# A change to a kernel

A Trainium2 kernel in Tile. Each change is traced through the code before it is run; then its result is given, and at the end why.

## The inputs

From the reference program:

~~~python
kernel_name = 'mk_seq_postln_d2_jaxref_r8_3eb1c5'
~~~

The reference program's inputs, by name, type and shape:

~~~text
L0_attn_x: float32 [16, 256, 128]
L0_attn_norm_scale: float32 [128]
L0_attn_wq: float32 [128, 16, 64]
L0_attn_wk: float32 [128, 16, 64]
L0_attn_wv: float32 [128, 16, 64]
L0_attn_w_out: float32 [16, 64, 128]
L0_attn_b_out: float32 [128]
L0_ffn_router_w: float32 [128, 8]
L0_ffn_router_b: float32 [8]
L0_ffn_sw1: float32 [128, 256]
L0_ffn_sb1: float32 [256]
L0_ffn_sw2: float32 [256, 128]
L0_ffn_sb2: float32 [128]
L0_ffn_rw1: float32 [8, 128, 256]
L0_ffn_rb1: float32 [8, 256]
L0_ffn_rw2: float32 [8, 256, 128]
L0_ffn_rb2: float32 [8, 128]
L1_attn_Wqkv: float32 [384, 128]
L1_attn_Wproj: float32 [128, 128]
L1_attn_bproj: float32 [128]
L1_ffn_router_w: float32 [8, 128]
L1_ffn_w1: float32 [8, 512, 128]
L1_ffn_w2: float32 [8, 128, 512]
~~~

## The kernel

This version passes the check below. Parts that the changes do not touch are left out, as marked.

~~~python
# ... lines 1 to 4 stand in the diff
from concourse.bass import ts
from concourse.masks import make_identity
from concourse._compat import with_exitstack
FP = mybir.dt.float32
AF = mybir.ActivationFunctionType
ALU = mybir.AluOpType
AX = mybir.AxisListType
PSUM = bass.MemoryType.PSUM
P = 128
D = 128
NTOK = 16 * 256
GT = 512
NG = NTOK // GT
NC = GT // P
NE = 8
NE0 = 9
HC0 = 2
HC1 = 4
# ... lines 23 to 29 stand in the diff
    ctx: ExitStack,
    tc: tile.TileContext,
    x,
    nscale,
    wq,
    wk,
    wv,
    wout,
    bout,
    rw0,
    rb0,
    w1_0,
    b1_0,
# ... lines 43 to 51 left out
):
# ... lines 53 to 55 left out
    const = ctx.enter_context(tc.tile_pool(name="const", bufs=1))
    sb = ctx.enter_context(tc.tile_pool(name="sb", bufs=2))
    sm = ctx.enter_context(tc.tile_pool(name="sm", bufs=2))
    ps_s = ctx.enter_context(tc.tile_pool(name="ps_s", bufs=2, space=PSUM))
    ps_t = ctx.enter_context(tc.tile_pool(name="ps_t", bufs=2, space=PSUM))
    ps_m = ctx.enter_context(tc.tile_pool(name="ps_m", bufs=2, space=PSUM))
    xg = []
    for g in range(NG):
        xg.append(const.tile([P, NC, D], FP, tag=f"x{g}", name=f"x{g}"))
    def load_x(g):
        nc.sync.dma_start(out=xg[g].rearrange("p (b c) d -> p b (c d)", b=2), in_=grouped(x, g))
    def loaded(name, shape, src):
        t = const.tile(shape, FP, tag=name, name=name)
# ... lines 69 to 72 left out
    wq_s = loaded("wq", [P, NP * P], wq)
    wk_s = loaded("wk", [P, NP * P], wk)
    wv_s = loaded("wv", [P, NP * P], wv)
    load_x(1)
    wout_s = loaded("wout", [P, NP, D], wout.rearrange("(c p) d -> p c d", p=P))
    bout_s = loaded("bout", [P, D], bout.partition_broadcast(P))
    for g in range(2, NG):
# ... lines 80 to 83 left out
    b1_0s = loaded("b1_0", [P, NE0, HC0], b1_0.rearrange("p (e c) -> p e c", c=HC0))
    w2_0s = loaded("w2_0", [P, HC0, D], w2_0[NE].rearrange("(c p) d -> p c d", p=P))
    b2_0s = loaded("b2_0", [NE0, D], b2_0)
# ... lines 87 to 90 left out
    ident = const.tile([P, P], FP, tag="ident", name="ident")
    make_identity(nc, ident)
    mhalf = const.tile([P, NC], FP, tag="mhalf", name="mhalf")
    nc.gpsimd.memset(mhalf, -0.5)
    before = const.tile([P, NE, NE], FP, tag="before", name="before")
    nc.gpsimd.memset(before, 0.0)
    for e in range(1, NE):
        nc.gpsimd.memset(before[:, e, 0:e], 1.0)
    earlier = const.tile([P, P], FP, tag="earlier", name="earlier")
    nc.gpsimd.memset(earlier, 1.0)
    nc.gpsimd.affine_select(
        earlier, earlier, pattern=[[1, P]], compare_op=ALU.is_gt, fill=0.0, base=0, channel_multiplier=-1
    )
    ones = const.tile([P, P], FP, tag="ones", name="ones")
    nc.gpsimd.memset(ones, 1.0)
    upto = const.tile([P, NE, NE], FP, tag="upto", name="upto")
    nc.gpsimd.memset(upto, 0.0)
    for e in range(NE):
        nc.gpsimd.memset(upto[:, e, 0 : e + 1], 1.0)
    CS = [NC * len(w) for w in WAVES]
    NTS = [2 * c + 7 for c in CS]
    CM, NTM = max(CS), max(NTS)
    count = const.tile([P, NTM], FP, tag="count", name="count")
    nc.gpsimd.iota(count, pattern=[[1, NTM]], base=0, channel_multiplier=0, allow_small_or_imprecise_dtypes=True)
    count128 = const.tile([P, CM], FP, tag="count128", name="count128")
# ... lines 116 to 121 stand in the diff
        nc.sync.dma_start(
            out=rows[layer][w].rearrange("(t p) d -> p t d", p=P),
            in_=clear.unsqueeze(1).to_broadcast([P, NTS[w], D]),
        )
    def rsqrt(var, scale, eps, tag):
        v = sm.tile([P, NC], FP, tag=f"{tag}_v", name=f"{tag}_v")
        nc.vector.tensor_scalar(v, var, scale, eps, ALU.mult, ALU.add)
        r = sm.tile([P, NC], FP, tag=f"{tag}_r", name=f"{tag}_r")
        nc.gpsimd.tensor_tensor(r, v, mhalf, ALU.pow)
        return r
    def layernorm(y, o, tag="ln"):
        st = sm.tile([P, NC, 6], FP, tag=f"{tag}_st", name="ln_st")
        mv = sm.tile([P, NC, 2], FP, tag=f"{tag}_mv", name="ln_mv")
        for c in range(NC):
            nc.vector.bn_stats(st[:, c, :], y[:, c, :])
        for c in range(NC):
            nc.vector.bn_aggr(mv[:, c, :], st[:, c, :])
        r = rsqrt(mv[:, :, 1], 1.0, 1e-5, tag)
        for c in range(NC):
            nc.vector.tensor_scalar(
                o[:, c, :], y[:, c, :], mv[:, c, 0:1], r[:, c : c + 1], ALU.subtract, ALU.mult
            )
    def transposed(src):
        t = ps_t.tile([P, GT], FP, tag="t", name="t_x")
        for c in range(NC):
            nc.tensor.transpose(t[:, ts(c, P)], src[:, c, :], ident)
        return t
# ... lines 149 to 155 stand in the diff
            sq = sb.tile([P, D], FP, tag="sq", name=f"sq{g}_{c}", bufs=1)
            nc.scalar.activation(sq, xg[g][:, c, :], AF.Square, accum_out=ss[:, c : c + 1])
        r = rsqrt(ss, 1.0 / D, 1e-6, "rms")
        xn = sb.tile([P, NC, D], FP, tag="xn", name=f"xn{g}", bufs=1)
        for c in range(NC):
            nc.vector.tensor_scalar(xn[:, c, :], xg[g][:, c, :], r[:, c : c + 1], None, ALU.mult)
        nc.gpsimd.tensor_tensor(xg[g], xg[g], bout_s.unsqueeze(1).to_broadcast([P, NC, D]), ALU.add)
        return xn
    def turned(g, xn):
        t = transposed(xn)
        hT[g] = sb.tile([P, GT], FP, tag="hT", name=f"hT{g}")
        nc.vector.tensor_scalar(hT[g], t, nscale_s, None, ALU.mult)
    def queries(g, p):
        pq = ps_m.tile([P, GT], FP, tag="m", name=f"pq{g}_{p}")
        nc.tensor.matmul(pq, wq_s[:, ts(p, P)], hT[g], start=True, stop=True)
        qT[g, p] = sb.tile([P, GT], FP, tag="qT", name=f"qT{g}_{p}")
        nc.scalar.activation(qT[g, p], pq, AF.Copy, scale=DH**-0.5)
    def keys(g, p):
        pk = ps_m.tile([P, GT], FP, tag="m", name=f"pk{g}_{p}")
        nc.tensor.matmul(pk, wk_s[:, ts(p, P)], hT[g], start=True, stop=True)
        kT[g, p] = sb.tile([P, GT], FP, tag="kT", name=f"kT{g}_{p}")
        nc.vector.tensor_copy(kT[g, p], pk)
    def values(g, half, c):
        pv = ps_m.tile([P, 512], FP, tag="m", name=f"pv{g}_{half}_{c}")
        nc.tensor.matmul(pv, hT[g][:, ts(c, P)], wv_s[:, ts(half, 512)], start=True, stop=True)
        vs[g, half, c] = sb.tile([P, 512], FP, tag="v", name=f"v{g}_{half}_{c}", bufs=9)
        nc.scalar.copy(vs[g, half, c], pv)
    def scores(u):
        g, p, b = UNITS[u]
        sc[u] = ps_s.tile([P, 2, 2, 256], FP, tag="s", name=f"s{u}")
        for qc in range(2):
            for j in range(2):
                part = slice(j * DH, (j + 1) * DH)
                nc.tensor.matmul(
                    sc[u][:, j, qc, :],
                    qT[g, p][part, b * 256 + qc * P : b * 256 + (qc + 1) * P],
                    kT[g, p][part, ts(b, 256)],
# ... lines 193 to 216 stand in the diff
        for i in range(4):
            nc.gpsimd.tensor_scalar(pr[u][:, i, :], pr[u][:, i, :], rs[:, i : i + 1], 1.0, ALU.mult, ALU.mult)
    def turn(u):
        pT[u] = []
        for j in range(2):
            t = ps_t.tile([P, 2, 256], FP, tag="t", name=f"t{u}_{j}")
            for kc in range(2):
                for qc in range(2):
                    nc.tensor.transpose(t[:, kc, ts(qc, P)], pr[u][:, 2 * j + qc, ts(kc, P)], ident)
            s = sb.tile([P, 2, 256], FP, tag="pT", name=f"pT{u}_{j}", bufs=4)
            if j == 0:
                nc.vector.tensor_copy(s, t)
            else:
                nc.scalar.copy(s, t)
            pT[u].append(s)
    def attended(u):
        g, p, b = UNITS[u]
        if b == 0:
            oT[g, p] = sb.tile([P, GT], FP, tag="oT", name=f"oT{g}_{p}", bufs=6)
        po = ps_m.tile([P, 256], FP, tag="m", name=f"po{u}")
        for kc in range(2):
            for j in range(2):
                h = (2 * p + j) % 8
                nc.tensor.matmul(
                    po[j * DH : (j + 1) * DH, :],
                    vs[g, p // 4, 2 * b + kc][:, ts(h, DH)],
                    pT[u][j][:, kc, :],
                    start=(kc == 0),
                    stop=(kc == 1),
                )
        nc.scalar.copy(oT[g, p][:, ts(b, 256)], po)
    def project(g, half):
        py = ps_m.tile([P, NC, D], FP, tag="m", name=f"py{g}_{half}")
        ps = range(half * NP // 2, (half + 1) * NP // 2)
        for c in range(NC):
            for p in ps:
                nc.tensor.matmul(
                    py[:, c, :], oT[g, p][:, ts(c, P)], wout_s[:, p, :], start=(p == ps[0]), stop=(p == ps[-1])
                )
        if half == 0:
# ... lines 257 to 262 stand in the diff
        nc.scalar.copy(s, t)
        return s
    class Routing:
        pass
    def logits(xT, rw, rb, lg):
        pl = ps_m.tile([P, NC, NE], FP, tag="m", name="pl")
        for c in range(NC):
            nc.tensor.matmul(pl[:, c, :], xT[:, ts(c, P)], rw, start=True, stop=True)
        if rb is None:
# ... lines 272 to 304 stand in the diff
        s = small([P, C + 1, NE], "sums")
        nc.vector.memset(s[:, 0, :], 0.0)
        m = small([P, C, NE], "mask")
# ... lines 308 to 322 stand in the diff
            cmp,
            n[:, C, :].unsqueeze(2).to_broadcast(wide),
            count128[:, 0:C].unsqueeze(1).to_broadcast(wide),
            ALU.is_gt,
        )
        t = small([P, NE], "t")
        nc.vector.tensor_reduce(t, cmp, AX.X, ALU.add)
        up = small([P, NE, NE], "up")
        nc.vector.tensor_tensor(up, upto, t.unsqueeze(1).to_broadcast([P, NE, NE]), ALU.mult)
        incl = small([P, NE], "incl")
        nc.vector.tensor_reduce(incl, up, AX.X, ALU.add)
        base = small([P, NE], "base")
        nc.vector.tensor_tensor(base, incl, t, ALU.subtract)
        nc.vector.tensor_scalar(base, base, float(P), None, ALU.mult)
        at = small([P, C, NE], "at")
        nc.vector.tensor_tensor(at, n[:, 0:C, :], base.unsqueeze(1).to_broadcast([P, C, NE]), ALU.add)
        wide = [P, 2, C, NE]
        pm = small(wide, "pm")
        nc.vector.tensor_tensor(pm, first, at.unsqueeze(1).to_broadcast(wide), ALU.mult)
        pos = small([P, 2, C], "pos")
# ... lines 343 to 349 stand in the diff
            cmp2, incl.unsqueeze(1).to_broadcast(wide), count[:, 0:NT].unsqueeze(2).to_broadcast(wide), ALU.is_le
        )
        ef = small([P, NT], "ef")
        nc.vector.tensor_reduce(ef, cmp2, AX.X, ALU.add)
        nc.vector.tensor_scalar(ef, ef, float(NE - 1), None, ALU.min)
        r.expert = small([P, NT], f"ei{layer}", I32, 2)
        nc.vector.tensor_copy(r.expert, ef)
        gm = small([P, 2, C, NE], "pm")
# ... lines 358 to 364 stand in the diff
                ef.unsqueeze(2).to_broadcast(wide),
                count[:, 0:NE].unsqueeze(1).to_broadcast(wide),
                ALU.is_equal,
            )
            r.bias = small([P, NT, HC0], "bias", FP, 2)
            for c in range(HC0):
# ... lines 371 to 384 stand in the diff
                    in_=xg[WAVES[w][c // NC]][:, c % NC, :],
                    in_offset=None,
# ... lines 387 to 403 stand in the diff
        nh = hidden // P
        w1, w2 = (w1_0, w2_0) if layer == 0 else (w1_1, w2_1)
        w1 = w1.rearrange("e d h -> (e d) h")
        w2 = w2.rearrange("e h d -> (e h) d")
        NT = NTS[w]
        def load(t0):
            n = min(NT, t0 + QT) - t0
            xq = sb.tile([P, QT, D], FP, tag="xq", name="xq")
            nc.sync.dma_start(
                out=xq[:, 0:n, :],
                in_=rows[layer][w][t0 * P : (t0 + n) * P, :].rearrange("(t p) d -> p t d", p=P),
            )
            wts = []
            for t in range(t0, t0 + n):
                e = nc.values_load(
                    r.expert[0:1, t : t + 1],
                    engines=[mybir.EngineType.SP],
                    min_val=0,
                    max_val=NE - 1,
                    skip_runtime_bounds_check_because="the minimum with the last expert's number was taken",
                )
                if layer == 0:
                    both = sb.tile([P, 4, P], FP, tag="w", name="w_0", bufs=8)
                    wa, wb = both[:, 0:2], both[:, 2:4]
                else:
                    wa = sb.tile([P, 4, P], FP, tag="w", name="wa", bufs=8)
                    wb = sb.tile([P, 4, P], FP, tag="w", name="wb", bufs=8)
                nc.sync.dma_start(out=wa.rearrange("p c h -> p (c h)"), in_=w1[bass.ds(e * P, P), :])
                nc.sync.dma_start(
                    out=wb, in_=w2[bass.ds(e * hidden, hidden), :].rearrange("(c p) d -> p c d", p=P)
                )
                wts.append((wa, wb))
            return t0, n, xq, wts
        def turn_rows(t0, n, xq, wts):
            px = ps_t.tile([P, QT, P], FP, tag="t", name="px")
            for q in range(n):
                nc.tensor.transpose(px[:, q, :], xq[:, q, :], ident)
            xT = sb.tile([P, QT, P], FP, tag="xqT", name="xqT")
            nc.scalar.copy(xT[:, 0:n, :], px[:, 0:n, :])
            return t0, n, xT, wts
        def up(t0, n, xT, wts):
            per = 4 // nh
            hs = []
            for q0 in range(0, n, per):
                qs = range(q0, min(n, q0 + per))
                ph = ps_m.tile([P, per, nh, P], FP, tag="m", name="ph")
                h = sb.tile([P, per, nh, P], FP, tag="h", name="h", bufs=5)
                for q in qs:
                    for c in range(nh):
# ... lines 453 to 468 stand in the diff
        def down(t0, n, hs, wts):
            po = ps_m.tile([P, QT, D], FP, tag="m", name="po_e")
            for q in range(n):
                for c in range(nh):
                    nc.tensor.matmul(
                        po[:, q, :], hs[q][:, c, :], wts[q][1][:, c, :], start=(c == 0), stop=(c == nh - 1)
                    )
            y = sb.tile([P, QT, D], FP, tag="yq", name="yq")
            nc.vector.tensor_copy(y[:, 0:n, :], po[:, 0:n, :])
            nc.sync.dma_start(
# ... lines 479 to 526 stand in the diff
            pq = ps_m.tile([P, 3, D], FP, tag="m", name="pqkv")
            nc.tensor.matmul(pq, xT[:, ts(c, P)], wqkv_s, start=True, stop=True)
# ... lines 529 to 535 stand in the diff
            q = qk[:, c, 0].rearrange("p (h d) -> p h d", d=DH1).unsqueeze(2).to_broadcast(full)
# ... lines 537 to 556 stand in the diff
            if c < NC:
                full = [P, NH1, DH1, NH1]
                a = sc1[:, c].unsqueeze(2).to_broadcast(full)
                v = vv[:, c].rearrange("p (d g) -> p d g", g=NH1).unsqueeze(1).to_broadcast(full)
# ... lines 561 to 708 stand in the diff
    from concourse.bass_utils import run_bass_kernel_spmd
    a = {name: np.asarray(v) for name, v in inputs.items()}
    rows = a["L1_attn_Wqkv"].reshape(NH1, 3, DH1, D)
    wqkv = np.concatenate(
        [
            rows[:, 0].reshape(D, D),
            rows[:, 1].reshape(D, D),
            rows[:, 2].transpose(1, 0, 2).reshape(D, D),
        ]
    ).T
    b1 = np.concatenate([a["L0_ffn_rb1"], a["L0_ffn_sb1"][None]])
    arrays = {
        "x": a["L0_attn_x"].reshape(NTOK, D),
        "nscale": a["L0_attn_norm_scale"].reshape(D, 1),
        "wq": a["L0_attn_wq"].reshape(D, NP * P),
        "wk": a["L0_attn_wk"].reshape(D, NP * P),
        "wv": a["L0_attn_wv"].reshape(D, NP * P),
        "wout": a["L0_attn_w_out"].reshape(NP * P, D),
# ... lines 727 to 730 left out
        "b1_0": b1.reshape(NE0 * HC0, P).T,
# ... lines 732 to 742 left out
    for name, v in arrays.items():
        v = np.ascontiguousarray(v)
        given[f"in_{name}_dram"] = v
        args.append(
            nc.dram_tensor(f"in_{name}_dram", v.shape, mybir.dt.from_np(v.dtype), kind="ExternalInput").ap()
        )
    args.append(nc.dram_tensor("out_dram", (NTOK, D), FP, kind="ExternalOutput").ap())
# ... lines 750 to 753 left out
~~~

## The check

Each version is built for the chip and then run in the instruction-level simulator with its race detector on. The run must end, and the outputs must be finite and agree with the reference within bounds. A version can fail by a data race, a semaphore race, a deadlock, NaN or inf, wrong values, a read of memory that it has not written, or a refusal by the build. The simulator fills memory that was never written with NaN and refuses most reads of bytes that still belong to an earlier tile. Tile gives a tile its slot at its first write; tiles of one tag take their slots in the order in which the code first writes them, while other ready work may be reordered; a deadlock over slots is found when the kernel is built.

## Change 1, to the kernel above

~~~diff
--- before.py
+++ after.py
@@ -1,4 +1,4 @@
-from contextlib import ExitStack, nullcontext
+from contextlib import ExitStack
 import concourse.bass as bass
 import concourse.tile as tile
 from concourse import mybir
@@ -23,7 +23,7 @@
 NP = 8
 DH = 64
 NH1, DH1 = 16, 8
-WAVES = ((0, 1), (2, 3), (4, 5), (6, 7))
+WAVES = ((0,), (1, 2), (3, 4), (5, 6), (7,))
 I32 = mybir.dt.int32
 @with_exitstack
 def two_layers(
@@ -116,6 +116,7 @@
     nc.gpsimd.iota(count128, pattern=[[P, CM]], base=0, channel_multiplier=0, allow_small_or_imprecise_dtypes=True)
     clear = const.tile([P, D], FP, tag="clear", name="clear")
     nc.gpsimd.memset(clear, 0.0)
+    apart = const.tile([P, 1], FP, tag="apart", name="apart")
     rows = [[tc.dram_tile([n * P, D], FP, name=f"rows{i}_{w}") for w, n in enumerate(NTS)] for i in range(2)]
     outs = [[tc.dram_tile([n * P, D], FP, name=f"outs{i}_{w}") for w, n in enumerate(NTS)] for i in range(2)]
     def cleared(layer, w):
@@ -149,7 +150,7 @@
     LAG = 3
     UNITS = [(g, p, b) for g in range(NG) for p in range(NP) for b in range(2)]
     hT, qT, kT, vs, oT = {}, {}, {}, {}, {}
-    sc, pr, su, pT, ya = {}, {}, {}, {}, {}
+    sc, nm, pr, su, pT, ya = {}, {}, {}, {}, {}, {}
     def normalised(g):
         ss = sm.tile([P, NC], FP, tag="ss", name=f"ss{g}")
         for c in range(NC):
@@ -193,24 +194,22 @@
                     start=True,
                     stop=True,
                 )
-    order = {"exp": None, "gelu": None}
-    def behind(other):
-        return tc.issue_after(order[other].ins) if order[other] is not None else nullcontext()
+    def maxima(u):
+        nm[u] = sm.tile([P, 4], FP, tag="nm", name=f"nm{u}", bufs=4)
+        s = sc[u].rearrange("p j q k -> p (j q) k")
+        nc.vector.tensor_reduce(nm[u], s, AX.X, ALU.max, negate=True)
     def exponentials(u):
-        nm = sm.tile([P, 4], FP, tag="nm", name=f"nm{u}", bufs=4)
         s = sc[u].rearrange("p j q k -> p (j q) k")
-        nc.vector.tensor_reduce(nm, s, AX.X, ALU.max, negate=True)
         pr[u] = sb.tile([P, 4, 256], FP, tag="pr", name=f"pr{u}", bufs=LAG + 2)
         su[u] = sm.tile([P, 4], FP, tag="su", name=f"su{u}", bufs=4)
         for i in range(4):
-            with behind("gelu"):
-                order["exp"] = nc.scalar.activation(
-                    pr[u][:, i, :],
-                    s[:, i, :],
-                    AF.Exp,
-                    bias=nm[:, i : i + 1],
-                    accum_out=su[u][:, i : i + 1],
-                )
+            nc.scalar.activation(
+                pr[u][:, i, :],
+                s[:, i, :],
+                AF.Exp,
+                bias=nm[u][:, i : i + 1],
+                accum_out=su[u][:, i : i + 1],
+            )
     def probabilities(u):
         rs = sm.tile([P, 4], FP, tag="rs", name=f"rs{u}", bufs=4)
         nc.vector.reciprocal(rs, su[u])
@@ -257,6 +256,11 @@
             ya[g] = sb.tile([P, NC, D], FP, tag="ya", name=f"ya{g}", bufs=1)
         nc.vector.tensor_tensor(ya[g], py, ya[g] if half else xg[g], ALU.add)
     ready = set()
+    held = []
+    def taken(name, most=1):
+        while held.count(name) >= most:
+            yield 0
+        held.append(name)
     def across(src, tag, bufs=2):
         t = transposed(src)
         s = sb.tile([P, GT], FP, tag=tag, name=tag, bufs=bufs)
@@ -272,33 +276,34 @@
             nc.vector.tensor_copy(lg, pl)
         else:
             nc.vector.tensor_tensor(lg, pl, rb.unsqueeze(1).to_broadcast([P, NC, NE]), ALU.add)
+    def small(shape, name, dt=FP, bufs=1):
+        return sm.tile(shape, dt, tag=f"r_{name}", name=f"r_{name}", bufs=bufs)
     def route(r, lg, layer, C, NT):
-        def small(shape, name, dt=FP, bufs=1):
-            return sm.tile(shape, dt, tag=f"r_{name}", name=f"r_{name}", bufs=bufs)
         mx = small([P, C], "mx")
         nc.vector.tensor_reduce(mx, lg, AX.X, ALU.max)
         nc.vector.tensor_tensor(lg, lg, mx.unsqueeze(2).to_broadcast([P, C, NE]), ALU.subtract)
+        yield 0.0, 0.5, 0.0, 0.0
         ex = small([P, C, NE], "ex")
-        with behind("gelu"):
-            order["exp"] = nc.scalar.activation(ex, lg, AF.Exp)
-        yield 0.0, 0.5
+        nc.scalar.activation(ex, lg, AF.Exp)
+        yield 0.0, 0.0, 0.3, 0.0
         rs = small([P, C], "rs")
         nc.vector.tensor_reduce(rs, ex, AX.X, ALU.add)
         nc.vector.reciprocal(rs, rs)
         pb = small([P, C, NE], "pb")
         nc.vector.tensor_tensor(pb, ex, rs.unsqueeze(2).to_broadcast([P, C, NE]), ALU.mult)
-        full = [P, C, NE, NE]
-        one, other = pb.unsqueeze(3).to_broadcast(full), pb.unsqueeze(2).to_broadcast(full)
-        pair = sb.tile([P, 2, C, NE, NE], FP, tag="prod", name="r_pair", bufs=2)
-        gt, eq = pair[:, 0], pair[:, 1]
-        nc.vector.tensor_tensor(gt, other, one, ALU.is_gt)
-        nc.vector.tensor_tensor(eq, other, one, ALU.is_equal)
-        yield 0.0, 2.0
-        nc.vector.tensor_tensor(eq, eq, before.unsqueeze(1).to_broadcast(full), ALU.mult)
-        nc.vector.tensor_tensor(gt, gt, eq, ALU.add)
         rank = small([P, C, NE], "rank")
-        nc.vector.tensor_reduce(rank, gt, AX.X, ALU.add)
-        yield 0.0, 2.1
+        for c0 in range(0, C, 4):
+            full = [P, 4, NE, NE]
+            part = pb[:, c0 : c0 + 4]
+            one, other = part.unsqueeze(3).to_broadcast(full), part.unsqueeze(2).to_broadcast(full)
+            gt, ties = small(full, "gt"), small([P, 4, NE], "ties")
+            nc.vector.tensor_tensor(gt, other, one, ALU.is_gt)
+            nc.vector.tensor_reduce(rank[:, c0 : c0 + 4], gt, AX.X, ALU.add)
+            nc.vector.tensor_tensor(gt, other, one, ALU.is_equal)
+            nc.vector.tensor_tensor(gt, gt, before.unsqueeze(1).to_broadcast(full), ALU.mult)
+            nc.vector.tensor_reduce(ties, gt, AX.X, ALU.add)
+            nc.vector.tensor_tensor(rank[:, c0 : c0 + 4], rank[:, c0 : c0 + 4], ties, ALU.add)
+            yield 0.0, 2.3, 0.0, 0.0
         first = small([P, 2, C, NE], "first")
         for k in range(2):
             nc.vector.tensor_scalar(first[:, k], rank, float(k), None, ALU.is_equal)
@@ -308,15 +313,15 @@
         nc.vector.tensor_tensor(m, first[:, 0], first[:, 1], ALU.add)
         for c in range(C):
             nc.vector.tensor_tensor(s[:, c + 1, :], s[:, c, :], m[:, c, :], ALU.add)
-        yield 0.0, 2.0
+        yield 0.0, 2.0, 0.0, 0.0
         pc = ps_m.tile([P, C + 1, NE], FP, tag="m", name="pc")
         flat = pc.rearrange("p c e -> p (c e)")
         nc.tensor.matmul(flat[:, 0 : C * NE], earlier, m.rearrange("p c e -> p (c e)"), start=True, stop=False)
         nc.tensor.matmul(flat[:, 0 : C * NE], ones, s[:, 0:C].rearrange("p c e -> p (c e)"), start=False, stop=True)
         nc.tensor.matmul(pc[:, C, :], ones, s[:, C, :], start=True, stop=True)
         n = small([P, C + 1, NE], "n")
-        nc.vector.tensor_copy(n, pc)
-        yield 0.7, 0.3
+        nc.scalar.copy(n, pc)
+        yield 0.7, 0.0, 0.3, 0.0
         wide = [P, NE, C]
         cmp = small(wide, "cmp")
         nc.vector.tensor_tensor(
@@ -343,7 +348,7 @@
         nc.vector.tensor_reduce(pos, pm, AX.X, ALU.add)
         r.pos = small([P, 2, C], f"pi{layer}", I32, 2)
         nc.vector.tensor_copy(r.pos, pos)
-        yield 0.0, 2.2
+        yield 0.0, 2.2, 0.0, 0.0
         wide = [P, NT, NE]
         cmp2 = small(wide, "cmp2")
         nc.vector.tensor_tensor(
@@ -358,7 +363,7 @@
         nc.vector.tensor_tensor(gm, first, pb.unsqueeze(1).to_broadcast([P, 2, C, NE]), ALU.mult)
         r.gate = small([P, 2, C], f"gate{layer}", FP, 2)
         nc.vector.tensor_reduce(r.gate, gm, AX.X, ALU.add)
-        yield 0.0, 1.5
+        yield 0.0, 1.5, 0.0, 0.0
         if layer == 0:
             nc.vector.tensor_tensor(
                 cmp2,
@@ -371,14 +376,15 @@
                 bm = small(wide, "bm")
                 nc.vector.tensor_tensor(bm, cmp2, b1_0s[:, 0:NE, c].unsqueeze(1).to_broadcast(wide), ALU.mult)
                 nc.vector.tensor_reduce(r.bias[:, :, c], bm, AX.X, ALU.add)
-            r.w = small([P, C, NE0], "w0")
+            r.w = small([P, C, NE0], "w0", FP, 2)
             nc.gpsimd.memset(r.w[:, :, NE:NE0], 1.0)
             nc.vector.tensor_tensor(r.w[:, :, 0:NE], m, pb, ALU.mult)
-            yield 0.0, 1.7
+            yield 0.0, 1.7, 0.0, 0.0
     def send(r, layer, w):
         key = f"send{layer}_{w}"
         for c in range(CS[w]):
             for k in range(2):
+                nc.gpsimd.memset(apart, 0.0)
                 i = nc.gpsimd.indirect_dma_start(
                     out=rows[layer][w][:, :],
                     out_offset=bass.IndirectOffsetOnAxis(ap=r.pos[:, k, c : c + 1], axis=0),
@@ -387,17 +393,47 @@
                 )
                 tc.declare_no_dep(i.ins, group=key, reason="no two of them write the same row")
                 tc.add_to_no_dep_group(key, i.ins)
-            if c % 2:
-                yield 0.0, 2.5
-    def fetched(r, layer, w, c, k):
-        y = sb.tile([P, D], FP, tag="y", name="y", bufs=8)
-        nc.gpsimd.indirect_dma_start(
-            out=y,
-            out_offset=None,
-            in_=outs[layer][w][:, :],
-            in_offset=bass.IndirectOffsetOnAxis(ap=r.pos[:, k, c : c + 1], axis=0),
-        )
-        return y
+            yield 0.0, 0.0, 0.0, 2.0
+    def gathered(r, layer, w, i):
+        g = WAVES[w][i]
+        yield from taken("y")
+        ys = {}
+        for c in range(NC):
+            for k in range(2):
+                y = sb.tile([P, D], FP, tag="y", name="y", bufs=8)
+                nc.gpsimd.indirect_dma_start(
+                    out=y,
+                    out_offset=None,
+                    in_=outs[layer][w][:, :],
+                    in_offset=bass.IndirectOffsetOnAxis(ap=r.pos[:, k, i * NC + c : i * NC + c + 1], axis=0),
+                )
+                ys[c, k] = y
+            yield 0.0, 0.0, 0.0, 2.0
+        yield 1
+        for c in range(NC):
+            for k in range(2):
+                gate = r.gate[:, k, i * NC + c : i * NC + c + 1]
+                nc.vector.scalar_tensor_tensor(xg[g][:, c], ys[c, k], gate, xg[g][:, c], ALU.mult, ALU.add)
+        held.remove("y")
+        yield 0.0, 2.8, 0.0, 0.0
+    def normed(y, o):
+        st = sm.tile([P, NC, 6], FP, tag="n_st", name="n_st")
+        mv = sm.tile([P, NC, 2], FP, tag="n_mv", name="n_mv")
+        for c in range(NC):
+            nc.vector.bn_stats(st[:, c, :], y[:, c, :])
+        for c in range(NC):
+            nc.vector.bn_aggr(mv[:, c, :], st[:, c, :])
+        v = sm.tile([P, NC], FP, tag="n_v", name="n_v")
+        nc.vector.tensor_scalar(v, mv[:, :, 1], 1.0, 1e-5, ALU.mult, ALU.add)
+        yield 0.0, 2.0, 0.0, 0.0
+        r = sm.tile([P, NC], FP, tag="n_r", name="n_r")
+        nc.gpsimd.tensor_tensor(r, v, mhalf, ALU.pow)
+        yield 0.0, 0.0, 0.0, 1.0
+        for c in range(NC):
+            nc.vector.tensor_scalar(
+                o[:, c, :], y[:, c, :], mv[:, c, 0:1], r[:, c : c + 1], ALU.subtract, ALU.mult
+            )
+        yield 0.0, 1.4, 0.0, 0.0
     QT = 4
     def lists(r, layer, w):
         hidden = (HC0, HC1)[layer] * P
@@ -453,16 +489,13 @@
                         nc.tensor.matmul(
                             ph[:, q - q0, c, :], wts[q][0][:, c, :], xT[:, q, :], start=True, stop=True
                         )
-                with behind("exp"):
-                    if layer == 1:
-                        order["gelu"] = nc.scalar.activation(h[:, 0], ph[:, 0], AF.Gelu)
-                    else:
-                        for q in qs:
-                            for c in range(nh):
-                                b = r.bias[:, t0 + q, c : c + 1]
-                                order["gelu"] = nc.scalar.activation(
-                                    h[:, q - q0, c, :], ph[:, q - q0, c, :], AF.Gelu, bias=b
-                                )
+                if layer == 1:
+                    nc.scalar.activation(h[:, 0], ph[:, 0], AF.Gelu)
+                else:
+                    for q in qs:
+                        for c in range(nh):
+                            b = r.bias[:, t0 + q, c : c + 1]
+                            nc.scalar.activation(h[:, q - q0, c, :], ph[:, q - q0, c, :], AF.Gelu, bias=b)
                 for q in qs:
                     hs.append(h[:, q - q0])
             return t0, n, hs, wts
@@ -479,48 +512,54 @@
                 out=outs[layer][w][t0 * P : (t0 + n) * P, :].rearrange("(t p) d -> p t d", p=P),
                 in_=y[:, 0:n, :],
             )
-        half = 0.22 * nh
+        half = 0.22 * nh * QT
+        yield from taken("lists")
         starts = list(range(0, NT, QT))
         lo = load(starts[0])
         yield 1
         for i in range(len(starts)):
             tr = turn_rows(*lo)
-            if i + 1 < len(starts):
+            yield 0.5, 0.0, 0.6, 0.0
+            ups = up(*tr)
+            if layer == 0 and i + 1 < len(starts):
                 lo = load(starts[i + 1])
-            yield 0.5, 0.0
-            if i:
-                down(*ups)
-                yield half * QT, 0.7
-            ups = up(*tr)
-            yield half * QT, 0.0
-        down(*ups)
-        yield half * QT, 0.7
+            yield half, 0.0, 5.4, 0.0
+            down(*ups)
+            if layer == 1 and i + 1 < len(starts):
+                lo = load(starts[i + 1])
+            yield half, 0.7, 0.0, 0.0
+            if layer == 1 and i + 1 < len(starts):
+                yield 1
+        held.remove("lists")
+        yield 1
     def shared(g, r, xT, c0):
+        yield from taken("lists")
         pw = ps_t.tile([NE0, GT], FP, tag="t", name="pw")
         for c in range(NC):
             nc.tensor.transpose(pw[:, ts(c, P)], r.w[:, c0 + c, :], ident)
         wT = sb.tile([NE0, GT], FP, tag="xqT", name="wT")
-        nc.vector.tensor_copy(wT, pw)
+        nc.scalar.copy(wT, pw)
         hs = []
         for c in range(HC0):
             ph = ps_m.tile([P, GT], FP, tag="m", name="ph0")
             nc.tensor.matmul(ph, w1_0s[:, ts(c, P)], xT, start=True, stop=True)
             h = sb.tile([P, GT], FP, tag="h", name="h0", bufs=5)
-            with behind("exp"):
-                order["gelu"] = nc.scalar.activation(h, ph, AF.Gelu, bias=b1_0s[:, NE, c : c + 1])
+            nc.scalar.activation(h, ph, AF.Gelu, bias=b1_0s[:, NE, c : c + 1])
             hs.append(h)
-        yield 2.2, 0.7
+        yield 2.2, 0.0, 4.6, 0.0
         po = ps_m.tile([P, NC, D], FP, tag="m", name="po0")
         for t in range(NC):
             nc.tensor.matmul(po[:, t, :], wT[:, ts(t, P)], b2_0s, start=True, stop=False)
             for c in range(HC0):
                 nc.tensor.matmul(po[:, t, :], hs[c][:, ts(t, P)], w2_0s[:, c, :], start=False, stop=(c == HC0 - 1))
         nc.vector.tensor_tensor(xg[g], po, xg[g], ALU.add)
-        yield 2.6, 0.7
+        held.remove("lists")
+        yield 2.6, 0.7, 0.0, 0.0
     def attention1(g):
+        yield from taken("attention1")
         xT = across(xg[g], "xT")
         nc.gpsimd.tensor_tensor(xg[g], xg[g], bproj_s.unsqueeze(1).to_broadcast([P, NC, D]), ALU.add)
-        yield 0.5, 0.0
+        yield 0.5, 0.0, 0.6, 1.3
         qk = sb.tile([P, NC, 2, D], FP, tag="qk", name="qk", bufs=1)
         vv = sb.tile([P, NC, D], FP, tag="vv", name="vv", bufs=2)
         for c in range(NC):
@@ -529,7 +568,7 @@
             nc.scalar.copy(qk[:, c], pq[:, 0:2])
             nc.scalar.copy(vv[:, c], pq[:, 2])
             if c % 2:
-                yield 1.3, 0.0
+                yield 1.3, 0.0, 1.4, 0.0
         sc1 = sb.tile([P, NC, NH1, NH1], FP, tag="sc", name="sc", bufs=1)
         for c in range(NC):
             full = [P, NH1, NH1, DH1]
@@ -537,20 +576,20 @@
             k = qk[:, c, 1].rearrange("p (g d) -> p g d", d=DH1).unsqueeze(1).to_broadcast(full)
             m = sb.tile(full, FP, tag="prod", name="qk_prod", bufs=2)
             nc.vector.tensor_tensor(m, q, k, ALU.mult)
+            yield 0.0, 2.3, 0.0, 0.0
             nc.vector.tensor_reduce(sc1[:, c], m, AX.X, ALU.add)
-            yield 0.0, 4.6
+            yield 0.0, 2.3, 0.0, 0.0
         mx = sm.tile([P, NC * NH1], FP, tag="c_mx", name="c_mx", bufs=1)
         sc3 = sc1.rearrange("p c h g -> p (c h) g")
         nc.vector.tensor_reduce(mx, sc3, AX.X, ALU.max)
+        yield 0.0, 1.2, 0.0, 0.0
         wide = [P, NC * NH1, NH1]
         nc.gpsimd.tensor_tensor(sc3, sc3, mx.unsqueeze(2).to_broadcast(wide), ALU.subtract)
+        yield 0.0, 0.0, 0.0, 1.9
         yield 1
-        with behind("gelu"):
-            order["exp"] = nc.scalar.activation(sc3, sc3, AF.Exp, scale=1.0 / 8.0)
+        nc.scalar.activation(sc3, sc3, AF.Exp, scale=1.0 / 8.0)
+        yield 0.0, 0.0, 1.0, 0.0
         rs = sm.tile([P, NC * NH1], FP, tag="c_rs", name="c_rs", bufs=1)
-        nc.vector.tensor_reduce(rs, sc3, AX.X, ALU.add)
-        nc.vector.reciprocal(rs, rs)
-        yield 0.0, 3.0
         o = sb.tile([P, NC, D], FP, tag="o1", name="o1", bufs=1)
         prods = []
         for c in range(NC + 1):
@@ -561,148 +600,161 @@
                 m = sb.tile(full, FP, tag="prod", name="av_prod", bufs=2)
                 nc.gpsimd.tensor_tensor(m, a, v, ALU.mult)
                 prods.append(m)
-            if c > 0:
+            if c == 0:
+                nc.vector.tensor_reduce(rs, sc3, AX.X, ALU.add)
+                nc.vector.reciprocal(rs, rs)
+            else:
                 nc.vector.tensor_reduce(
                     o[:, c - 1, :], prods[c - 1].rearrange("p h d g -> p (h d) g"), AX.X, ALU.add
                 )
-            yield 0.0, 2.3
+            yield 0.0, 2.3, 0.0, 4.5
+            yield 0
         o3 = o.rearrange("p c (h d) -> p (c h) d", d=DH1)
         nc.vector.tensor_tensor(o3, o3, rs.unsqueeze(2).to_broadcast([P, NC * NH1, DH1]), ALU.mult)
+        yield 0.0, 0.7, 0.0, 0.0
         oT1 = across(o, "xT")
-        yield 0.5, 0.7
+        yield 0.5, 0.0, 0.6, 0.0
         py = ps_m.tile([P, NC, D], FP, tag="m", name="py1")
         for c in range(NC):
             nc.tensor.matmul(py[:, c, :], oT1[:, ts(c, P)], wproj_s, start=True, stop=True)
-        y = sb.tile([P, NC, D], FP, tag="y1", name="y1")
+        yield from taken("y1")
+        y = sb.tile([P, NC, D], FP, tag="y1", name="y1", bufs=1)
         nc.vector.tensor_tensor(y, py, xg[g], ALU.add)
-        yield 0.9, 0.7
-        layernorm(y, xg[g])
-        yield 0.0, 3.4
+        yield 0.9, 0.7, 0.0, 0.0
+        yield from normed(y, xg[g])
+        held.remove("y1")
+        held.remove("attention1")
     def wave(w):
         groups, C, NT = WAVES[w], CS[w], NTS[w]
-        lg = sm.tile([P, C, NE], FP, tag="lg", name="lg")
+        while groups[0] not in ready:
+            yield 1
+        yield from taken("front")
+        lg = sm.tile([P, C, NE], FP, tag="lg0", name="lg0")
         xTs = {}
         for i, g in enumerate(groups):
             while g not in ready:
                 yield 1
-            xTs[g] = across(xg[g], "xT0", bufs=len(groups))
-            yield 0.5, 0.0
+            xTs[g] = across(xg[g], "xT0", bufs=2)
+            yield 0.5, 0.0, 0.6, 0.0
             logits(xTs[g], rw0_s, rb0_s, lg[:, ts(i, NC), :])
-            yield 0.9, 0.2
+            yield 0.9, 0.2, 0.0, 0.0
         r = Routing()
+        yield from taken("routed0", 2)
+        yield from taken("route")
         yield from route(r, lg, 0, C, NT)
+        held.remove("route")
         yield from send(r, 0, w)
         for i, g in enumerate(groups):
             yield from shared(g, r, xTs[g], i * NC)
+        held.remove("front")
         yield from lists(r, 0, w)
-        lg1 = sm.tile([P, C, NE], FP, tag="lg", name="lg1")
+        yield from taken("logits1", 2)
+        lg1 = sm.tile([P, C, NE], FP, tag="lg1", name="lg1")
         for i, g in enumerate(groups):
-            yield 1
-            ys = []
-            for c in range(NC):
-                ys.append([fetched(r, 0, w, i * NC + c, k) for k in range(2)])
-                if c % 2:
-                    yield 0.0, 1.0
-            yield 1
-            for c in range(NC):
-                for k in range(2):
-                    gate = r.gate[:, k, i * NC + c : i * NC + c + 1]
-                    nc.vector.scalar_tensor_tensor(xg[g][:, c], ys[c][k], gate, xg[g][:, c], ALU.mult, ALU.add)
-            yield 0.0, 2.8
-            layernorm(xg[g], xg[g])
-            yield 0.0, 3.4
+            yield from gathered(r, 0, w, i)
+            yield from normed(xg[g], xg[g])
             yield from attention1(g)
             xT = across(xg[g], "xT")
-            yield 0.5, 0.0
+            yield 0.5, 0.0, 0.6, 0.0
             logits(xT, rw1_s, None, lg1[:, ts(i, NC), :])
-            yield 0.9, 0.2
+            yield 0.9, 0.2, 0.0, 0.0
+        held.remove("routed0")
         r = Routing()
+        yield from taken("routed1", 2)
+        yield from taken("route")
         yield from route(r, lg1, 1, C, NT)
+        held.remove("route")
+        held.remove("logits1")
         yield from send(r, 1, w)
         yield from lists(r, 1, w)
         for i, g in enumerate(groups):
-            yield 1
-            ys = []
-            for c in range(NC):
-                ys.append([fetched(r, 1, w, i * NC + c, k) for k in range(2)])
-                if c % 2:
-                    yield 0.0, 1.0
-            yield 1
-            for c in range(NC):
-                for k in range(2):
-                    gate = r.gate[:, k, i * NC + c : i * NC + c + 1]
-                    nc.vector.scalar_tensor_tensor(xg[g][:, c], ys[c][k], gate, xg[g][:, c], ALU.mult, ALU.add)
-            yield 0.0, 2.8
-            y = sb.tile([P, NC, D], FP, tag="y1", name="y2")
-            layernorm(xg[g], y)
+            yield from gathered(r, 1, w, i)
+            yield from taken("y1")
+            y = sb.tile([P, NC, D], FP, tag="y1", name="ye", bufs=1)
+            yield from normed(xg[g], y)
+            held.remove("y1")
             nc.sync.dma_start(out=grouped(out, g), in_=y.rearrange("p (b c) d -> p b (c d)", b=2))
-            yield 0.0, 3.4
+        held.remove("routed1")
     chains = [[wave(w), 0] for w in range(len(WAVES))]
-    ROOM = (4.0, 5.0)
+    ROOM = (3.5, 4.5, 3.5, 6.0)
+    room = [0.0] * 4
+    def refill():
+        for e in range(4):
+            room[e] = min(room[e], 0.0) + ROOM[e]
     def steps(now):
-        pe, dve = ROOM
         for ch in list(chains):
-            while pe > 0 and dve > 0 and ch[1] <= now:
-                s = next(ch[0], None)
-                if s is None:
-                    chains.remove(ch)
-                    break
-                if isinstance(s, int):
-                    ch[1] = now + s
-                else:
-                    pe, dve = pe - s[0], dve - s[1]
-    turned(0, normalised(0))
-    queries(0, 0)
-    keys(0, 0)
-    for c in range(NC):
-        values(0, 0, c)
-    clears = [(i, w) for w in range(len(WAVES)) for i in range(2)]
-    xn = None
-    for u in range(len(UNITS) + LAG):
-        if u >= LAG:
-            turn(u - LAG)
-        if u < len(UNITS):
-            g, p, b = UNITS[u]
-            i = 2 * p + b
-            after = (g, p + 1) if p + 1 < NP else (g + 1, 0)
-            if after[0] < NG:
-                (keys if b else queries)(*after)
-            if i in (3, 5, 7, 9):
-                values(g, 1, (i - 3) // 2)
-            if i in (11, 13, 15) and g + 1 < NG:
-                values(g + 1, 0, (i - 11) // 2)
-            if i == 1 and g > 0:
-                values(g, 0, 3)
-            if i == 7 and g + 1 < NG:
-                turned(g + 1, xn)
-            if u >= 1:
+            if min(room) <= 0:
+                break
+            if ch[1] > now:
+                continue
+            s = next(ch[0], None)
+            if s is None:
+                chains.remove(ch)
+            elif isinstance(s, int):
+                ch[1] = now + s
+            else:
+                for e in range(4):
+                    room[e] -= s[e]
+    def everything():
+        turned(0, normalised(0))
+        queries(0, 0)
+        keys(0, 0)
+        for c in range(NC):
+            values(0, 0, c)
+        clears = [(i, w) for w in range(len(WAVES)) for i in range(2)]
+        xn = None
+        for u in range(len(UNITS) + LAG):
+            refill()
+            if u >= LAG:
+                turn(u - LAG)
+            if u < len(UNITS):
+                g, p, b = UNITS[u]
+                i = 2 * p + b
+                after = (g, p + 1) if p + 1 < NP else (g + 1, 0)
+                if after[0] < NG:
+                    (keys if b else queries)(*after)
+                if i in (3, 5, 7, 9):
+                    values(g, 1, (i - 3) // 2)
+                if i in (11, 13, 15) and g + 1 < NG:
+                    values(g + 1, 0, (i - 11) // 2)
+                if i == 1 and g > 0:
+                    values(g, 0, 3)
+                if i == 7 and g + 1 < NG:
+                    turned(g + 1, xn)
+                if u >= 1:
+                    probabilities(u - 1)
+                scores(u)
+                maxima(u)
+            elif u == len(UNITS):
                 probabilities(u - 1)
-            scores(u)
-        elif u == len(UNITS):
-            probabilities(u - 1)
-        if u >= LAG:
-            attended(u - LAG)
-        if u < len(UNITS):
-            exponentials(u)
-            if u % 4 == 2 and clears:
-                cleared(*clears.pop(0))
-            if i == 3 and g + 1 < NG:
-                xn = normalised(g + 1)
-            if i == NP + LAG:
-                project(g, 0)
-            if i == LAG and g > 0:
-                project(g - 1, 1)
-            if i == LAG + 1 and g > 0:
-                layernorm(ya[g - 1], xg[g - 1], "ln0")
-                ready.add(g - 1)
-        steps(u)
-    project(NG - 1, 1)
-    layernorm(ya[NG - 1], xg[NG - 1], "ln0")
-    ready.add(NG - 1)
-    u = len(UNITS) + LAG
-    while chains:
-        steps(u)
-        u += 1
+            steps(u)
+            if u >= LAG:
+                attended(u - LAG)
+            if u < len(UNITS):
+                exponentials(u)
+                if u % 3 == 2 and clears:
+                    cleared(*clears.pop(0))
+                if i == 3 and g + 1 < NG:
+                    xn = normalised(g + 1)
+                if i == NP + LAG:
+                    project(g, 0)
+                if i == LAG and g > 0:
+                    project(g - 1, 1)
+                if i == LAG + 1 and g > 0:
+                    layernorm(ya[g - 1], xg[g - 1], "ln0")
+                    ready.add(g - 1)
+            steps(u)
+        project(NG - 1, 1)
+        layernorm(ya[NG - 1], xg[NG - 1], "ln0")
+        ready.add(NG - 1)
+        u = len(UNITS) + LAG
+        while chains:
+            refill()
+            steps(u)
+            steps(u)
+            u += 1
+    with tc.manual_schedule():
+        everything()
 def kernel(**inputs):
     import numpy as np
     import concourse.bacc as bacc
~~~

### Trace

1. The hunks in order.
- Imports: `nullcontext` goes.
- `WAVES` becomes five waves of 1, 2, 2, 2, 1 groups.
- `apart` [P,1] is added, and `nm` becomes a dict.
- `behind`/`order` are removed, and `maxima` is split from `exponentials`.
- `held`/`taken` are added as build-time locks.
- `route` ranks four chunks at a time in `gt`/`ties` (sm, one slot each), and `n` is copied by ScalarE.
- `r.w` gets two slots, and `send` gains memsets.
- `gathered` and `normed` replace `fetched` and some layernorms.
- `lists`, `shared` and `attention1` get locks. Tag `y1` drops to one slot, and `lg` splits into `lg0`/`lg1`.
- The driver uses four budgets, and everything runs under `tc.manual_schedule()`.

2. Shapes of the new waves. `CS` is 4, 8, 8, 8, 4. `NTS = 2*c+7` gives 15, 23, 23, 23, 15. `CM` is 8, so `count128[:, 0:C]` fits. `pc` is [P,9,8], 288 bytes, inside one bank. `xg[WAVES[w][c // NC]]` has c//NC of 0 for wave 0 and 0 or 1 for wave 1. `clears` has ten entries, popped at u = 2, 5, ..., 29. Entry (0,0) goes at u=2, long before the first `ready.add(0)` at u=20. The DRAM rows are written before the scatter reaches them.

3. Ranking. Is `rank` the same value? The old code reduced `gt + eq*before`. The new code reduces `gt` into `rank`, overwrites `gt` with the equality times `before`, reduces that into `ties`, and adds. The trips are c0=0, and c0=4 when C=8, so all of `rank` is written before `first` reads it. `before` broadcasts over four chunks. All of this is fp32 on VectorE, and the values agree.

4. New engine operands. `nc.scalar.copy(n, pc)` and `nc.scalar.copy(wT, pw)` read PSUM on ScalarE, which the Trainium skill's PSUM page allows. The GpSimd memset of `apart` writes SBUF only, and nobody reads `apart`. `nm[u]` is written by `maxima(u)` before `exponentials(u)` in the same u. `small` moved outwards and uses only `sm`.

5. Does fixed order starve the attention slots? `sc` has 2 slots, and tile u is last read in `exponentials(u)`, before `scores(u+1)`. `pr` has 5 slots and is read by `turn` three units later. `oT` has 6: at i=11 tiles 0 to 4 are live when `project(g,0)` runs. `v` has 9: the tenth tile at i=13 takes the slot of (g,0,0), whose last reader `attended` was emitted by i=10. The 14th, at i=5, takes (g,1,0), last read by i=1. `hT`, `qT` and `kT` release a unit or more earlier. Every release precedes its need.

6. Locked slots. `w` has 8: layer 0 holds 4+4 with `load` before `down`; layer 1 uses 8 per load and loads after `down`. `h` has 5: `up` makes 2 (layer 0) or 4 (layer 1), and `down` follows before the next `up`. `shared` takes the same lock, so its `xqT` and two `h` tiles cannot mix with those. `y` has 8, exactly one `gathered` under lock "y", and the readers are all emitted before `held.remove("y")`. `xT0` has 2 under "front". Route's single slots lie under "route". `pos`, `gate`, `bias` and `expert` have 2 slots with "routed0"/"routed1" at 2. These close.

7. `prod` has 2 slots and now only `attention1` uses it, under its lock. Trip c=0 makes m0, c=1 makes m1 and reduces m0, c=2 takes m0's slot, and c=4 only reduces m3. Each reduction is emitted before its slot is wanted.

8. `xT` has 2. Chain w's logits copy and chain w+1's attention copy can be live together. The next taker is w+1's `oT1`, some twenty yields later, while w's reader comes one yield after its copy. That closes unless w is starved for that long.

9. `n_mv` has 2 and lives through three yields. Holders of "y1" count for one. Unlocked normeds after layer-0 `gathered` number at most two by "routed0", but their starts are spaced by lock "y", with four tuple yields and a `yield 1` each. Three at once needs a starved chain; it is possible on paper but not shown.

10. `y1` and PSUM `m`. `attention1` writes `py` by matmul, then runs `yield from taken("y1")`, and only then reads `py` on VectorE. Tag `m` has 2 slots. If "y1" is held, other code may emit two more `m` tiles. The second waits for a read that comes later on VectorE, behind work that depends on PE: a cycle.

11. When is "y1" held then? Not by another `attention1`, which is exclusive. Only the last stage of an older wave holds it, for the three yields of `normed`. Wave 0's last stage falls near u=75 by the budgets. Wave 1's `py` falls later, as g2 is ready only at u=52 and routing, sends and six list blocks follow. Waves 1/2, 2/3 and 3/4 may bring a final stage near a younger wave's attention. The hit must fall in a window of about two units. Rough budgets show no certain meeting.

12. Lock cycles at build. A holder of "attention1" wants "y1", whose holder wants nothing. "front" wants "routed0", "route" and "lists", and holders of these go on through "y", "attention1" and "logits1" without wanting "front". `steps` visits each chain once per call, so `yield 0` cannot spin. The loop ends.

13. Ordering of shared data. `send` reads `xg` before `shared` adds to it; that order is code order and Tile makes the waits. `declare_no_dep` still covers only scatters to distinct rows. The final `y` is read by DMA, emitted in the same step that frees "y1", and the next writer waits on the slot.

14. Weighing. The main danger is `py` held across `taken("y1")`, a slot deadlock that depends on wave timing and is not certain. It is also the riskiest new access for a pass: it closes when "y1" is free on arrival, since the loop in `taken` then yields nothing. The rest closes by locks and code order, apart from the starved-chain case of `n_mv` in step 9. The forecast is a pass, with deadlock as the main alternative.

Verdict before the run: it passes the check (chance of passing: 66 in 100).

### Result

The version passed the check.

## Why change 1 passed

A near version deadlocked:

~~~text
DeadlockException: Deadlock detected!
Tile xT0_7216 (needed by I-7217, InstTensorCopy from kernel.py::267) is waiting for a slot of tag 'xT0' (without tag= or offset=, a tile's tag is its name) of pool 'sb' (bufs=2); all of that tag's slots are held by xT0_4748, xT0_6057.
If the tiles on a line above must be live at the same time, raise bufs= for their tag or give some of them another tag.
  line 794, in kernel: with tile.TileContext(nc) as tc:
~~~

From that version to this one (the hunks that bear on the fault; 6 others are left out):

~~~diff
--- before.py
+++ after.py
@@ -623,10 +623,11 @@
         yield 0.9, 0.7, 0.0, 0.0
         yield from normed(y, xg[g])
-        held.discard("y1")
-        held.discard("attention1")
+        held.remove("y1")
+        held.remove("attention1")
     def wave(w):
         groups, C, NT = WAVES[w], CS[w], NTS[w]
         while groups[0] not in ready:
             yield 1
+        yield from taken("front")
         lg = sm.tile([P, C, NE], FP, tag="lg0", name="lg0")
         xTs = {}
@@ -639,11 +640,14 @@
             yield 0.9, 0.2, 0.0, 0.0
         r = Routing()
+        yield from taken("routed0", 2)
         yield from taken("route")
         yield from route(r, lg, 0, C, NT)
-        held.discard("route")
+        held.remove("route")
         yield from send(r, 0, w)
         for i, g in enumerate(groups):
             yield from shared(g, r, xTs[g], i * NC)
+        held.remove("front")
         yield from lists(r, 0, w)
+        yield from taken("logits1", 2)
         lg1 = sm.tile([P, C, NE], FP, tag="lg1", name="lg1")
         for i, g in enumerate(groups):
~~~

The place that broke there is tag `xT0`, with `bufs=2`. A wave writes one `xT0` per group in `across`, and the last reader of each is the first matmul loop of `shared`, emitted only after `route` and `send`. A wave that waits for "route" or "lists" therefore keeps its tiles.

In the near version the next wave could start as soon as `groups[0]` was ready. Its message shows a third tile, `xT0_7216`, needed by the copy in `across` while `xT0_4748` and `xT0_6057` hold both slots. Which waves own them is not printed; the three tiles belong to more than one, since no wave has more than two groups. The readers that would free a slot likely stand later in the fixed order.

Here `yield from taken("front")` precedes the first `across`, and `held.remove("front")` follows the last `shared`. One wave's two tiles are then the most in use, and their readers are emitted before another wave writes the tag.

The rule comes from the message and the code: a tag must never need more live tiles than `bufs`. The other locks that these hunks add ("routed0", "logits1") are not tied to a failure by this run.

On a chip. No chip run of this version is shown, and a pass in the simulator leaves that open.

The trace in hindsight. Step 6 decided it with "`xT0` has 2 under "front"", in one clause without tracing the readers. Step 14 ranked another place as riskiest.

Step 10, "The second waits for a read that comes later", is false: slots come from a free pool, `py` holds one of two, and every other `m` tile is evacuated before its code yields. Step 14's "a slot deadlock that depends on wave timing" inherits this.

Step 9, "lives through three yields": `mv` crosses two; its last read precedes the third.

Step 8, "some twenty yields later": 26 from the copy to `oT1`, and by then the attention copy has been read, so a slot is free even while the logits copy waits.

Step 11's "near u=75" is a guess. The pass settles the slot doubts of steps 8 to 11 for this build only.

To carry over. When generators that share a small tag are interleaved in a fixed order, count the tiles held across every yield up to the last emitted reader, and check that a lock spans first write to last reader whenever two generators could exceed `bufs`.
